# A change to a kernel

A Trainium2 kernel in raw Bass. Each change is traced through the code before it is run; then its result is given, and at the end why.

## The inputs

From the reference program:

~~~python
kernel_name = 'mk_xattn_ffn_d2_seqx_r4_f7cb9f'
~~~

The reference program's inputs, by name, type and shape:

~~~text
x: float32 [16, 128, 512]
ctx_2048: float32 [16, 128, 512]
mask_BxS2_bk0: bool [16, 128]
L0_xattn_decay: float32 []
L0_xattn_W_in: float32 [512, 512]
L0_xattn_b_in: float32 [512]
L0_xattn_W_out: float32 [512, 512]
L0_xattn_b_out: float32 [512]
L0_xattn_gamma: float32 [512]
L0_xattn_beta: float32 [512]
L0_ffn_w_gate: float32 [2048, 512]
L0_ffn_w_up: float32 [2048, 512]
L0_ffn_w_down: float32 [512, 2048]
L0_ffn_ln_weight: float32 [2048]
L1_ffn_gate_w: float32 [8, 512]
L1_ffn_w_gate: float32 [8, 256, 512]
L1_ffn_w_up: float32 [8, 256, 512]
L1_ffn_w_down: float32 [8, 512, 256]
L1_ffn_sh_gate: float32 [512, 512]
L1_ffn_sh_up: float32 [512, 512]
L1_ffn_sh_down: float32 [512, 512]
L1_ffn_se_gate_w: float32 [1, 512]
~~~

## The kernel

This version passes the check below. Parts that the changes do not touch are left out, as marked.

~~~python
from contextlib import ExitStack
import numpy as np
import concourse.bass as bass
from concourse import mybir
ALU = mybir.AluOpType
ACT = mybir.ActivationFunctionType
AX = mybir.AxisListType
F32 = mybir.dt.float32
BF16 = mybir.dt.bfloat16
F16 = mybir.dt.float16
U8 = mybir.dt.uint8
U32 = mybir.dt.uint32
P = 128
MAGIC = 1.5 * 2.0 ** 23
LN_EPS = 1e-5
# ... lines 16 to 18 left out
WSCALE = 64.0
MASKED = -1e30
def pipelined(eng, body, tiles):
    body(0, 0, True, False, False)
    body(1, 1, True, True, False)
    with eng.Fori(0, (tiles - 2) // 2) as i:
        for j in range(2):
            body(i * 2 + 2 + j, j, True, True, True)
    if tiles % 2:
# ... lines 28 to 33 stand in the diff
    with eng.Fori(0, (tiles - 2) // 2) as i:
        for j in range(2):
            body(i * 2 + 2 + j, j)
    if tiles % 2:
        body(tiles - 1, 0)
def model_kernel(nc, x, ctx_in, ctxT_in, mask, decay, w_inT, b_in, w_outT, b_out, gamma, beta,
                 f_gateT, f_upT, f_downT, ln_weight, routerT, e_gateT, e_upT, e_downT,
                 s_gateT, s_upT, s_downT, se_gateT, out):
    B, S, D = x.shape
    T = B * S // P
    DC = D // P
    I = f_gateT.shape[1]
    IC = I // P
    NE, _, H = e_gateT.shape
    HC = H // P
    NSH = s_gateT.shape[1] // H
    NBLK = 2 * T + NE - 1
    CH = 512
    NCH = I // CH
    RAW = DC * 2 * H + HC * D
    ATT_SCALE = float(D) ** -0.5
    assert S == P and D == CH and T % 2 == 0
    es = ExitStack()
    with es:
        def sb(name, shape, dt):
            return es.enter_context(nc.sbuf_tensor(name, shape, dt))
        def sem(name):
            return es.enter_context(nc.semaphore(name))
        x_sb = sb("x_sb", [P, T, D], F32)
        big = sb("big", [P, 28672], F32)
# ... lines 64 to 66 left out
        reg_c = sb("reg_c", [P, 8192], F32)
        reg_x = sb("reg_x", [P, DC * T * P], BF16)
        pair = sb("pair", [P, 2 * D], F32)
        gamma_b, beta_b = pair[:, 0:D], pair[:, D:2 * D]
        extra = sb("extra", [P, 1296], F32)
# ... lines 72 to 74 left out
        ident = sb("ident", [P, P], F32)
        small = sb("small", [P, 960], F32)
        cols = [0]
        def tiny(n):
            cols[0] += n
            assert cols[0] <= 960
            return small[:, cols[0] - n:cols[0]]
        ctx_sb = reg_a[:].rearrange("p (t d) -> p t d", t=T)
# ... lines 83 to 109 left out
        junk = reg_b[:, 3072:3072 + I // 2].bitcast(BF16)
        abs_part = tiny(3 * DC)
# ... lines 112 to 118 stand in the diff
        tmp16 = tiny(T)
        rstd = tiny(T)
        neg_half = tiny(T)
# ... lines 122 to 129 left out
        rlim = tiny(2)
        rrec = tiny(2)
# ... lines 132 to 144 stand in the diff
        ve1 = tiny(2)
        rs1 = tiny(2)
        nmax = tiny(2)
# ... lines 148 to 160 stand in the diff
        rt_raw = extra[:, 1152:1152 + DC * (NE + 1)].rearrange("p (c e) -> p c e", c=DC)
        rt_hi = extra[:, 1190:1208].bitcast(F16).rearrange("p (c e) -> p c e", c=DC)
        rt_lo = extra[:, 1208:1226].bitcast(F16).rearrange("p (c e) -> p c e", c=DC)
        TE = T * NE
        routed_h = extra[:, 1228:1228 + TE // 2].bitcast(BF16)
        cmp_row = extra[0:1, 0:NBLK * NE].rearrange("p (n e) -> p n e", n=NBLK)
        def routing(n):
            return extra[:, TE * n:TE * (n + 1)].rearrange("p (t e) -> p t e", t=T)
        logit, first, second, cand, scr, iota8 = [routing(n) for n in range(6)]
        carry, before = routing(6), routing(7)
        m1, m2, least1, least2, w1, w2, sgate = [tiny(T) for _ in range(7)]
        e_pair = tiny(2 * T).rearrange("p (k t) -> p k t", k=2)
# ... lines 173 to 181 left out
        expert_f = xq[:, 0, 4 * NBLK:6 * NBLK].bitcast(F32)
        tokens_of = tiny(NBLK).bitcast(U32)
        expert_of = tiny(NBLK).bitcast(U32)
        token_now = tiny(2).bitcast(U32)
        GT = CH // P
        NG = T // GT
        sg_s = pair[:].rearrange("p (s n) -> p s n", s=2)
        hT_s = [v.bitcast(F16).rearrange("p (k c n) -> p k c n", k=2, c=HC) for v in (tail, last_x)]
        xg = extra[:, 0:1024].bitcast(F16).rearrange("p (s n) -> p s n", s=2)
        xgT = tail.bitcast(F16).rearrange("p (s n) -> p s n", s=2)
        sg_r = pair[:, 0:2 * H].rearrange("p (s n) -> p s n", s=2)
# ... lines 193 to 199 stand in the diff
        x_landed = sem("x_landed")
        rows_landed = sem("rows_landed")
# ... lines 202 to 204 left out
        raw_landed = [sem(f"raw{i}_landed") for i in range(3)]
# ... lines 206 to 247 left out
        mask_landed = sem("mask_landed")
        ctx2_landed = sem("ctx2_landed")
        dve_c = sem("dve_c")
        ve_done = sem("ve_done")
        rs_done = sem("rs_done")
        xh_done = sem("xh_done")
        xh_tr = sem("xh_tr")
        xhT_done = sem("xhT_done")
        score_mm = sem("score_mm")
        nmax_done = sem("nmax_done")
        prob_done = sem("prob_done")
        prob_tr = sem("prob_tr")
        probT_done = sem("probT_done")
        read_mm = sem("read_mm")
        x3_done = sem("x3_done")
        rt_landed = sem("rt_landed")
        rt_done = sem("rt_done")
        iota_done = sem("iota_done")
        dve_d = sem("dve_d")
        vd_done = sem("vd_done")
        rd_done = sem("rd_done")
        xn_done = sem("xn_done")
        xn_tr = sem("xn_tr")
        xnT_done = sem("xnT_done")
        logit_mm = sem("logit_mm")
# ... lines 273 to 279 stand in the diff
        hot_done = sem("hot_done")
        rank_mm = sem("rank_mm")
# ... lines 282 to 286 left out
        experts_known = sem("experts_known")
# ... lines 288 to 295 left out
        xg_tr = sem("xg_tr")
        xgT_hi = sem("xgT_hi")
        xgT_lo = sem("xgT_lo")
        hr_hi = sem("hr_hi")
        hr_lo = sem("hr_lo")
        hT_done = sem("hT_done")
# ... lines 302 to 305 left out
        w_hi_done = sem("w_hi_done")
        w_lo_done = sem("w_lo_done")
        gu_mm = sem("gu_mm")
        silu_d = sem("silu_d")
        hd_done = sem("hd_done")
        hd_tr = sem("hd_tr")
        dn_mm = sem("dn_mm")
        acc_done = sem("acc_done")
# ... lines 314 to 319 stand in the diff
        table = nc.dram_tensor("token_table", [P * NBLK, 1], U32).ap()
        y_dram = nc.dram_tensor("expert_rows", [NBLK * P, D], F32).ap()
# ... lines 322 to 324 left out
        ctxT_v = ctxT_in.rearrange("b (c p) m -> p c b m", p=P)
# ... lines 326 to 330 left out
        flat_raw = [reg_b, reg_c, reg_a]
        def alone(eng):
# ... lines 333 to 343 stand in the diff
        def _(sp):
            for v, r in ((b_in, b_in_row), (b_out, b_out_row)):
                sp.dma_start(r, v.rearrange("(a n) -> a n", a=1)).then_inc(rows_landed, 16)
            sp.dma_start(decay_row, decay).then_inc(rows_landed, 16)
            sp.dma_start(ctx_sb, ctx_v).then_inc(ctx_landed, 16)
# ... lines 349 to 351 left out
            sp.dma_start(w_in_sb, w_inT.rearrange("(c p) e -> p c e", p=P)).then_inc(win_landed, 16)
            sp.dma_start(w_out_sb, w_outT.rearrange("(c p) e -> p c e", p=P)).then_inc(win_landed, 16)
            for v, r in ((gamma, gamma_b), (beta, beta_b)):
                sp.dma_start(r[:], v.partition_broadcast(P)).then_inc(vec_landed, 16)
            sp.dma_start(raw_sb[0], raw_v[0]).then_inc(raw_landed[0], 16)
            sp.dma_start(raw_sb[1], raw_v[1]).then_inc(raw_landed[1], 16)
            sp.wait_ge(cbar_mm, 1)
            sp.dma_start(raw_sb[2], raw_v[2]).then_inc(raw_landed[2], 16)
# ... lines 360 to 405 stand in the diff
            by_pairs(sp, store_rows, NBLK)
            for g in range(NG):
                sp.wait_ge(acc_done, T + (g + 1) * GT)
                sp.dma_start(out_v[:, g * GT:(g + 1) * GT, :], x_sb[:, g * GT:(g + 1) * GT, :]).then_inc(stored, 16)
            sp.wait_ge(stored, 16 * NG)
        @block.gpsimd
        def _(pool):
            pool.memset(ident[:], 0.0).then_inc(consts_ready, 1)
# ... lines 414 to 435 left out
            with pool.Fori(0, T // 2) as i:
                for j in range(2):
# ... lines 438 to 444 left out
                    alone(pool)
                    pool.tensor_scalar(ms[:, j:j + 1], sumsq[:, j:j + 1], 1.0 / I, RMS_EPS, ALU.mult, ALU.add)\
                        .then_inc(ms_done, 1)
# ... lines 448 to 458 stand in the diff
            pool.iota(iota_n, pattern=[[1, NBLK]], base=0, channel_multiplier=0,
# ... lines 460 to 463 left out
            pool.memset(ones_h, 1.0).then_inc(iota_done, 1)
# ... lines 465 to 475 stand in the diff
                for t in range(T):
                    pool.indirect_dma_start(table, bass.IndirectOffsetOnAxis(place_u[:, a, t:t + 1], 0),
                                            token_id[:, t:t + 1], None).then_inc(table_written, 16)
            pool.wait_ge(table_landed, 16)
            pool.wait_ge(experts_known, 1)
            for j in range(2):
                pool.wait_ge(xn_stored[j], T // 2 * 16)
# ... lines 483 to 503 left out
        def _(act):
# ... lines 505 to 527 left out
            def ffn(t, j, now, back1, back2):
# ... lines 529 to 541 left out
                if back1:
                    act.wait_ge(s_h_done, t)
                    act.activation(hl_buf[:, 1 - j, :], hl_buf[:, 1 - j, :], ACT.Copy, bias=MAGIC,
                                   scale=s_h[:, 1 - j:2 - j]).then_inc(hs_done, 1)
                silu(3)
                if now:
                    act.wait_ge(h_done, t * NCH + NCH + 2)
# ... lines 549 to 585 stand in the diff
            act.activation(e_pair, e_pair, ACT.Exp).then_inc(eexp_done, 1)
            def shared(v):
                for g in range(NG):
                    for c in range(HC):
                        m = (v * NG + g) * HC + c
# ... lines 591 to 593 left out
                        act.activation(sg_s[:, m % 2, :], bank[m % 2], ACT.Silu, scale=1.0 / WSCALE).then_inc(s_silu, 1)
# ... lines 595 to 601 left out
            for j in range(2):
                act.wait_ge(xn_stored[j], T // 2 * 16)
            shared(0)
            act.sem_inc(y_ready, 2)
            def routed(t, j, now, back1, back2):
                b = 1 - j
                if isinstance(t, int) and t == 1:
                    act.wait_ge(s_down_mm, T)
                    for n in range((NE + 1) * NPC, (NE + 2) * NPC):
                        split_high(n)
# ... lines 612 to 622 stand in the diff
                        act.wait_ge(y_stored[j], slot_count(t - 2))
                    act.activation(y_out[:, j, :], bank[4 + j], ACT.Copy).then_inc(y_ready, 1)
            pipelined(act, routed, NBLK)
# ... lines 626 to 629 left out
        def _(pe):
# ... lines 631 to 674 left out
            def ffn(t, j, now, back1, back2):
# ... lines 676 to 688 left out
                if back2:
                    pe.wait_ge(hq_done, t + 1)
                    for half, sem_h in ((0, hqT_a), (1, hqT_b)):
                        for c in range(IC // 2):
                            k = half * IC // 2 + c
                            last = pe.transpose(bank[4 + half].bitcast(BF16)[:, c * P:(c + 1) * P],
# ... lines 695 to 697 left out
                if back2:
# ... lines 699 to 702 left out
                    for k in range(IC):
                        last = pe.matmul(bank[6 + j], hqT[:, k, :], wq_down[:, k, :],
                                         start=(k == 0), stop=(k == IC - 1))
                    last.then_inc(down_mm, 1)
# ... lines 707 to 753 stand in the diff
            def shared_down(v, g, dn):
                for k in range(GT):
                    n = (v * NG + g) * GT + k
                    if n >= 2:
                        pe.wait_ge(acc_done, n - 1)
                    if k == 0:
                        pe.wait_ge(s_hi, (v * NG + g + 1) * HC)
                        pe.wait_ge(s_lo, (v * NG + g + 1) * HC)
                    i = 0
                    for part, ww in ((0, 0), (0, 1), (1, 0)):
                        for c in range(HC):
                            last = pe.matmul(bank[4 + n % 2], hT_s[g % 2][:, part, c, k * P:(k + 1) * P],
                                             dn[ww][:, c, :], start=(i == 0), stop=(i == 3 * HC - 1))
# ... lines 767 to 773 stand in the diff
                        m = (v * NG + g) * HC + c
                        if m >= 2:
                            pe.wait_ge(s_hid, m - 1)
                        for x_or_y, at, done in ((0, 0, s_gate_mm), (2, H, s_up_mm)):
                            i = 0
                            for part, ww in ((0, 0), (0, 1), (1, 0)):
                                for k in range(DC):
                                    last = pe.matmul(bank[x_or_y + m % 2],
# ... lines 782 to 789 left out
            def weights_of(e):
                w = w_all[:, e, :] if isinstance(e, int) else w_all[:, bass.ds(e, 1), :].rearrange("p a w -> p (a w)")
                gu = [w[:, p * RAW:p * RAW + DC * 2 * H].rearrange("p (c i) -> p c i", c=DC) for p in range(2)]
                dn = [w[:, p * RAW + DC * 2 * H:(p + 1) * RAW].rearrange("p (c o) -> p c o", c=HC) for p in range(2)]
                return gu, dn
            pe.wait_ge(xnT_done, T)
            shared(0)
            pe.wait_ge(w_lo_done, (NE + 1) * NPC)
            pe.wait_ge(experts_known, 1)
            pe.wait_ge(acc_done, T)
# ... lines 800 to 808 stand in the diff
                        pe.wait_ge(hd_done, t - 2)
                    n = 0
                    for part, ww in ((0, 0), (0, 1), (1, 0)):
                        if part == 1:
                            pe.wait_ge(xgT_lo, t)
                        for c in range(DC):
                            at = (part * DC + c) * P
                            last = pe.matmul(bank[b], xgT[:, b, at:at + P], gu[ww][:, c, :],
# ... lines 817 to 853 left out
        def _(dve):
            dve.sem_inc(h_done, 2)
            dve.sem_inc(hq_done, 2)
            def tile(buf, t):
                return buf[:, bass.ds(t, 1), :].rearrange("p a d -> p (a d)")
# ... lines 859 to 984 left out
            def ffn(t, j, now, back1, back2):
# ... lines 986 to 1017 left out
                if back1:
                    dve.wait_ge(hs_done, t)
                    dve.tensor_scalar(hq, hl_buf[:, b, :], MAGIC, None, ALU.subtract).then_inc(hq_done, 1)
                if back2:
                    dve.wait_ge(down_mm, t - 1)
# ... lines 1023 to 1089 stand in the diff
            n = 2 * T
            dve.wait_ge(logit_done, 2 * T)
            dve.wait_ge(iota_done, 1)
            def wide(v):
                return v.unsqueeze(2).to_broadcast([P, T, NE])
            def step(ins):
                ins.then_inc(dve_d, 1)
# ... lines 1097 to 1170 left out
            dve.wait_ge(dve_d, n + 5)
            step(dve.scalar_tensor_tensor(place, place, 1.0 - NBLK * P, slot, ALU.mult, ALU.add))
            dve.wait_ge(dve_d, n + 6)
            dve.tensor_copy(place_u, place).then_inc(place_done, 1)
            n += 6
            step(dve.tensor_tensor(cmp_row, iota_n[0:1, :].unsqueeze(2).to_broadcast([1, NBLK, NE]),
                                   ends[0:1, :].unsqueeze(1).to_broadcast([1, NBLK, NE]), ALU.is_ge))
# ... lines 1178 to 1184 stand in the diff
                    t = g * GT + k
                    m = v * T + t
# ... lines 1187 to 1189 left out
                    dve.scalar_tensor_tensor(x_sb[:, t, :], bank[4 + m % 2], sgate[:, t:t + 1], x_sb[:, t, :],
                                             ALU.mult, ALU.add).then_inc(acc_done, 1)
            def routed_sum(t):
                for a, w in ((0, w1), (1, w2)):
                    i = 2 * t + a
                    dve.wait_ge(ya_landed[i % (2 * NPC)], 16 * (i // (2 * NPC) + 1))
                    if a:
                        dve.wait_ge(ya_used, i)
                    dve.scalar_tensor_tensor(x_sb[:, t, :], ya[:, i % (2 * NPC), :], w[:, t:t + 1], x_sb[:, t, :],
                                             ALU.mult, ALU.add).then_inc(ya_used, 1)
            def shared(v):
# ... lines 1201 to 1206 stand in the diff
                                                 ALU.mult, ALU.mult).then_inc(s_hid, 1)
                        dve.wait_ge(s_hi, m + 1)
                        dve.tensor_tensor(hT_s[g % 2][:, 1, c, :], sg_s[:, m % 2, :], hT_s[g % 2][:, 0, c, :],
                                          ALU.subtract).then_inc(s_lo, 1)
                        if v == 0:
                            for k in range(NPC):
# ... lines 1213 to 1221 stand in the diff
                b = 1 - j
# ... lines 1223 to 1242 stand in the diff
           L0_xattn_gamma, L0_xattn_beta, L0_ffn_w_gate, L0_ffn_w_up, L0_ffn_w_down, L0_ffn_ln_weight, L1_ffn_gate_w,
           L1_ffn_w_gate, L1_ffn_w_up, L1_ffn_w_down, L1_ffn_sh_gate, L1_ffn_sh_up, L1_ffn_sh_down, L1_ffn_se_gate_w):
# ... lines 1245 to 1269 left out
~~~

## The check

Each version is built for the chip and then run in the instruction-level simulator with its race detector on. The run must end, and the outputs must be finite and agree with the reference within bounds. A version can fail by a data race, a semaphore race, a deadlock, NaN or inf, wrong values, a read of memory that it has not written, or a refusal by the build. The simulator fills memory that was never written with NaN and refuses most reads of bytes that still belong to an earlier tile. The race detector takes semaphore waits and drains, with what follows from them, as order. Queue order serves between TensorE's matmuls and transposes, except in the row-tile case below; on another engine it does not order a compute instruction's write after an earlier compute instruction's read, whatever the distance. It also counts as data races, when nothing orders them, two engines on one PSUM bank and 32-partition quadrant, reads included; two matmuls from different row tiles of one tiling mode into one bank and quadrant; and two Pool instructions in which different Q7 cores both read or both write the same 16 partitions, the cores being counted from each operand's start partition. A wait on an engine's compute instruction covers its earlier compute instructions. Most reads of SBUF or PSUM bytes last written under another tensor's name are refused, padding included.

## Change 1, to the kernel above

~~~diff
--- before.py
+++ after.py
@@ -28,6 +28,15 @@
         body(tiles - 1, 0, True, True, True)
     body(tiles, tiles % 2, False, True, True)
     body(tiles + 1, (tiles + 1) % 2, False, False, True)
+def staged(eng, body, tiles, depth):
+    head = depth + depth % 2
+    for n in range(head):
+        body(n, n % 2, lambda k: n - k >= 0)
+    with eng.Fori(0, (tiles - head) // 2) as i:
+        for j in range(2):
+            body(i * 2 + (head + j), j, lambda k: True)
+    for n in range(tiles, tiles + depth):
+        body(n, n % 2, lambda k: n - k < tiles)
 def by_pairs(eng, body, tiles):
     body(0, 0)
     body(1, 1)
@@ -112,7 +121,8 @@
         wabs = tiny(3)
         wmean = tiny(3)
         wscale = tiny(3)
-        stats = tiny(6 * T).rearrange("p (t s) -> p t s", s=6)
+        stats_flat = tiny(6 * T)
+        stats = stats_flat.rearrange("p (t s) -> p t s", s=6)
         mean2 = tiny(T)
         mean = tiny(T)
         vpe = tiny(T)
@@ -132,13 +142,14 @@
         s_h = tiny(2)
         dq_h = tiny(2)
         ctxT_sb = reg_b[:].rearrange("p (c n) -> p c n", c=DC)
-        mask_sb = reg_x[:, 0:T * P // 2].bitcast(U8)
-        negb = reg_x[:, 1024:1024 + 2 * T * P].bitcast(F32).rearrange("p (t m) -> p t m", t=T)
+        mask_sb = extra[:, 0:T * P // 4].bitcast(U8)
+        negb = reg_x[:, 0:2 * T * P].bitcast(F32).rearrange("p (t m) -> p t m", t=T)
         xh = pair[:].rearrange("p (s d) -> p s d", s=2)
-        xhT = reg_c[:, 1024:2048].rearrange("p (s d) -> p s d", s=2)
-        smx = reg_c[:, 2048:2304].rearrange("p (s d) -> p s d", s=2)
-        prob = reg_c[:, 2304:2560].rearrange("p (s d) -> p s d", s=2)
-        probT = reg_c[:, 2560:2816].rearrange("p (s d) -> p s d", s=2)
+        xhT = big[:, 0:1024].rearrange("p (s d) -> p s d", s=2)
+        xn = big[:, 1024:2048].rearrange("p (s d) -> p s d", s=2)
+        smx = big[:, 2048:2304].rearrange("p (s d) -> p s d", s=2)
+        prob = big[:, 2304:2560].rearrange("p (s d) -> p s d", s=2)
+        probT = big[:, 2560:2816].rearrange("p (s d) -> p s d", s=2)
         valid = tiny(T)
         st1 = tiny(12).rearrange("p (s k) -> p s k", s=2)
         mv = tiny(4).rearrange("p (s k) -> p s k", s=2)
@@ -148,13 +159,17 @@
         rsum = tiny(2)
         rv = tiny(2)
         rv2 = tiny(2)
+        st2 = stats_flat[:, 0:12].rearrange("p (s k) -> p s k", s=2)
+        mv2 = stats_flat[:, 12:16].rearrange("p (s k) -> p s k", s=2)
+        ve2 = stats_flat[:, 16:18]
+        rs2 = stats_flat[:, 18:20]
         xnT = reg_c[:].bitcast(F16).rearrange("p (c n) -> p c n", c=2 * DC)
         tail = big[:, 9 * RAW:9 * RAW + 1024]
-        xhl = tail.bitcast(F16).rearrange("p (s n) -> p s n", s=2)
         RS = 1024
         NPC = RAW // RS
-        stage = reg_x[:, 0:2 * NPC * RS].bitcast(F32).rearrange("p (s w) -> p s w", s=NPC)
+        stage = reg_x[:, 0:2 * RAW].bitcast(F32)
         last_x = reg_x[:, 2 * NPC * RS:2 * NPC * RS + 2048].bitcast(F32)
+        xhl = last_x.bitcast(F16).rearrange("p (s n) -> p s n", s=2)
         w_all = big[:, 0:(NE + 1) * RAW].bitcast(F16).rearrange("p (e w) -> p e w", e=NE + 1)
         lower_h = extra[:, 1024:1024 + P // 2].bitcast(BF16)
         ones_h = extra[:, 1088:1088 + P // 2].bitcast(BF16)
@@ -193,7 +208,7 @@
         h_hl = pair[:, 2 * H:4 * H].bitcast(F16).rearrange("p (s n) -> p s n", s=2)
         hT_r = xq
         y_out = last_x.rearrange("p (s n) -> p s n", s=2)
-        ya = stage[:].rearrange("p s w -> p (s w)").rearrange("p (s n) -> p s n", n=D)
+        ya = stage.rearrange("p (s n) -> p s n", n=D)
         psum = es.enter_context(nc.psum_tensor("psum", [P, 8 * CH], F32))
         bank = [psum[:, i * CH:(i + 1) * CH] for i in range(8)]
         consts_ready = sem("consts_ready")
@@ -273,7 +288,8 @@
         edif_done = sem("edif_done")
         eexp_done = sem("eexp_done")
         weights_done = sem("weights_done")
-        w_landed = [sem(f"w{i}_landed") for i in range(NPC)]
+        w_landed = [sem(f"w{i}_landed") for i in range(NE + 2)]
+        ctxT_landed = [sem(f"ctxT{i}_landed") for i in range(4)]
         xhl_hi_done = sem("xhl_hi_done")
         xhl_done = sem("xhl_done")
         xn_stored = [sem(f"xn{i}_stored") for i in range(2)]
@@ -314,6 +330,7 @@
         stored = sem("stored")
         lnw_landed = sem("lnw_landed")
         smx_done = sem("smx_done")
+        mask_done = sem("mask_done")
         rv_done = sem("rv_done")
         logit_done = sem("logit_done")
         xn_dram = nc.dram_tensor("xn_rows", [T * P, 2 * D], F16).ap()
@@ -333,11 +350,14 @@
             eng.nop(nofuse=True)
         def slot_count(t):
             return (t // 2) * 16
+        def raw_unit(u):
+            return big[:, (u + 1) * RAW:(u + 2) * RAW] if u < NE else stage
         def piece_of(n, part):
             u, k = divmod(n, NPC)
-            e = u - 1 if 1 <= u <= NE else NE
             at = part * RAW + k * RS
-            return w_all[:, e, at:at + RS]
+            return w_all[:, u % (NE + 1), at:at + RS]
+        def raw_piece_of(n):
+            return raw_unit(n // NPC)[:, n % NPC * RS:(n % NPC + 1) * RS]
         def raw_piece(m, c):
             return flat_raw[m][:, c * 4 * CH:(c + 1) * 4 * CH]
         @block.sync
@@ -360,46 +380,42 @@
             sp.wait_ge(wq_done, 3)
             sp.dma_start(lnw_b, ln_weight.partition_broadcast(P)).then_inc(lnw_landed, 16)
             sp.dma_start(ctx_sb, ctx_v).then_inc(ctx2_landed, 16)
+            sp.dma_start(mask_sb, mask.partition_broadcast(P)).then_inc(mask_landed, 16)
             sp.wait_ge(x2_done, T)
-            for c in range(DC):
-                sp.dma_start(ctxT_sb[:, c, :].rearrange("p (b m) -> p b m", b=T), ctxT_v[:, c]).then_inc(ctx2_landed, 16)
-            sp.dma_start(mask_sb, mask.partition_broadcast(P)).then_inc(mask_landed, 16)
+            for q in range(4):
+                for c in range(DC):
+                    sp.dma_start(ctxT_sb[:, c, :].rearrange("p (b m) -> p b m", b=T)[:, q * T // 4:(q + 1) * T // 4, :],
+                                 ctxT_v[:, c, q * T // 4:(q + 1) * T // 4, :]).then_inc(ctxT_landed[q], 16)
             with nc.allow_non_contiguous_dma(reason="router columns are narrow"):
                 sp.dma_start(rt_raw[:, :, 0:NE], routerT.rearrange("(c p) e -> p c e", p=P)).then_inc(rt_landed, 16)
                 sp.dma_start(rt_raw[:, :, NE:NE + 1], se_gateT.rearrange("(c p) e -> p c e", p=P)).then_inc(rt_landed, 16)
             sp.wait_ge(iota_done, 3)
             sp.dma_start(table.rearrange("(p n) a -> p (n a)", n=NBLK), zeros).then_inc(table_cleared, 16)
-            def load_weights(n):
-                u, k = divmod(n, NPC)
-                s = n % NPC
-                if n >= NPC:
-                    sp.wait_ge(w_lo_done, n - NPC + 1)
+            def load_weights(u):
                 if 1 <= u <= NE:
                     gate_w, up_w, down_w = e_gateT[u - 1], e_upT[u - 1], e_downT[u - 1]
                 else:
                     v = u // NE
                     gate_w, up_w, down_w = [s_gateT[:, v * H:(v + 1) * H], s_upT[:, v * H:(v + 1) * H],
                                             s_downT[v * H:(v + 1) * H, :]]
-                if k < NPC - 1:
-                    pieces = stage[:, s, :].rearrange("p (c g i) -> p c g i", c=2, g=2)
-                    for g, w in ((0, gate_w), (1, up_w)):
-                        sp.dma_start(pieces[:, :, g, :], w[k * 2 * P:(k + 1) * 2 * P, :]
-                                     .rearrange("(c p) i -> p c i", p=P)).then_inc(w_landed[s], 16)
-                else:
-                    sp.dma_start(stage[:, s, :].rearrange("p (c o) -> p c o", c=HC),
-                                 down_w.rearrange("(c p) o -> p c o", p=P)).then_inc(w_landed[s], 32)
-            sp.wait_ge(x3_done, T)
-            for n in range(NPC):
-                load_weights(n)
+                raw = raw_unit(u)
+                gu = raw[:, 0:DC * 2 * H].rearrange("p (c g i) -> p c g i", c=DC, g=2)
+                for g, w in ((0, gate_w), (1, up_w)):
+                    sp.dma_start(gu[:, :, g, :], w.rearrange("(c p) i -> p c i", p=P)).then_inc(w_landed[u], 16)
+                sp.dma_start(raw[:, DC * 2 * H:].rearrange("p (c o) -> p c o", c=HC),
+                             down_w.rearrange("(c p) o -> p c o", p=P)).then_inc(w_landed[u], 16)
+            for u in range(3):
+                load_weights(u)
             for t in range(T):
                 sp.wait_ge(xhl_done, t + 1)
                 sp.dma_start(xn_dram[t * P:(t + 1) * P, :], xhl[:, t % 2, :]).then_inc(xn_stored[t % 2], 16)
-            for n in range(NPC, (NE + 1) * NPC):
-                load_weights(n)
+            sp.wait_ge(x3_done, T)
+            for u in range(3, NE + 1):
+                load_weights(u)
             sp.wait_ge(table_written, 2 * T * 16)
             sp.dma_start(tokens_of, table.rearrange("(p n) a -> p (n a)", n=NBLK)).then_inc(table_landed, 16)
-            for n in range((NE + 1) * NPC, (NE + 2) * NPC):
-                load_weights(n)
+            sp.wait_ge(w_lo_done, (NE + 1) * NPC)
+            load_weights(NE + 1)
             def store_rows(n, j):
                 sp.wait_ge(y_ready, n + 3)
                 sp.dma_start(y_dram[bass.ds(n * P, P), :], y_out[:, j, :]).then_inc(y_stored[j], 16)
@@ -448,11 +464,6 @@
                     pool.wait_ge(ms_done, t + 1)
                     pool.tensor_tensor(rinv[:, j:j + 1], ms[:, j:j + 1], neg_half[:, 0:1], ALU.pow)\
                         .then_inc(rinv_done, 1)
-            with pool.Fori(0, T // 2) as i:
-                for j in range(2):
-                    pool.wait_ge(ve_done, i * 2 + j + 1)
-                    pool.tensor_tensor(rs1[:, j:j + 1], ve1[:, j:j + 1], neg_half[:, 0:1], ALU.pow)\
-                        .then_inc(rs_done, 1)
             pool.wait_ge(x2_done, T)
             pool.iota(iota8, pattern=[[0, T], [1, NE]], base=0, channel_multiplier=0,
                       allow_small_or_imprecise_dtypes=True).then_inc(iota_done, 1)
@@ -465,11 +476,17 @@
             pool.wait_ge(iota_done, 6)
             pool.affine_select(out=lower_h, in_=lower_h, compare_op=ALU.is_gt, fill=0.0, base=0,
                                pattern=[[1, P]], channel_multiplier=-1).then_inc(iota_done, 1)
-            with pool.Fori(0, T // 2) as i:
-                for j in range(2):
-                    pool.wait_ge(vd_done, i * 2 + j + 1)
-                    pool.tensor_tensor(rs1[:, j:j + 1], ve1[:, j:j + 1], neg_half[:, 0:1], ALU.pow)\
-                        .then_inc(rd_done, 1)
+            def attend(n, j, on):
+                if on(0):
+                    pool.wait_ge(ve_done, n + 1)
+                    pool.tensor_tensor(rs1[:, j:j + 1], ve1[:, j:j + 1], neg_half[:, 0:1], ALU.pow).then_inc(rs_done, 1)
+                b = 1 - j
+                if on(3):
+                    pool.wait_ge(vd_done, n - 2)
+                    pool.tensor_tensor(rs2[:, b:b + 1], ve2[:, b:b + 1], neg_half[:, 0:1], ALU.pow).then_inc(rd_done, 1)
+                    pool.wait_ge(xhl_hi_done, n - 2)
+                    pool.tensor_tensor(xhl[:, b, D:2 * D], xn[:, b, :], xhl[:, b, 0:D], ALU.subtract).then_inc(xhl_done, 1)
+            staged(pool, attend, T, 5)
             pool.wait_ge(table_cleared, 16)
             pool.wait_ge(place_done, 1)
             for a in range(2):
@@ -549,37 +566,39 @@
                     act.activation(junk, h_buf[:, j, :], ACT.Square,
                                    accum_out=sumsq[:, j:j + 1]).then_inc(sq_done, 1)
             pipelined(act, ffn, T)
-            def attend(t, j, now, back1, back2):
-                if now:
-                    act.wait_ge(xh_tr, t + 1)
-                    act.activation(xhT[:, j, :], bank[j], ACT.Copy).then_inc(xhT_done, 1)
-                if back1:
-                    act.wait_ge(nmax_done, t)
-                    act.activation(prob[:, 1 - j, :], smx[:, 1 - j, :], ACT.Exp, bias=nmax[:, 1 - j:2 - j],
-                                   accum_out=rsum[:, 1 - j:2 - j]).then_inc(prob_done, 1)
-                    act.wait_ge(prob_tr, t)
-                    act.activation(probT[:, 1 - j, :], bank[5 - j][:, 0:P], ACT.Copy).then_inc(probT_done, 1)
-            pipelined(act, attend, T)
             act.wait_ge(rt_landed, 32)
             act.activation(rt_hi, rt_raw, ACT.Copy, scale=WSCALE).then_inc(rt_done, 1)
-            def route(t, j, now, back1, back2):
+            def attend(n, j, on):
                 b = 1 - j
-                if now:
-                    act.wait_ge(xn_done, t + 1)
-                    if not isinstance(t, int) or t >= 2:
-                        act.wait_ge(xn_tr, t - 1)
-                        act.wait_ge(xn_stored[j], slot_count(t))
-                    act.activation(xhl[:, j, 0:D], xh[:, j, :], ACT.Copy).then_inc(xhl_hi_done, 1)
-                if back1:
-                    act.wait_ge(xn_tr, t)
+                if on(1):
+                    act.wait_ge(xh_tr, n)
+                    act.activation(xhT[:, b, :], bank[7 * b], ACT.Copy).then_inc(xhT_done, 1)
+                if on(2):
+                    act.wait_ge(prob_tr, n - 1)
+                    act.activation(probT[:, j, :], bank[2][:, 0:P], ACT.Copy).then_inc(probT_done, 1)
+                if on(4):
+                    act.wait_ge(xn_tr, n - 3)
                     alone(act)
-                    act.activation(xnT[:, :, bass.ds((t - 1) * P, P)],
-                                   bank[b].bitcast(F16).rearrange("p (c n) -> p c n", c=2 * DC),
+                    act.activation(xnT[:, :, bass.ds((n - 4) * P, P)],
+                                   bank[5].bitcast(F16).rearrange("p (c n) -> p c n", c=2 * DC),
                                    ACT.Copy).then_inc(xnT_done, 1)
-            pipelined(act, route, T)
+                if on(3):
+                    act.wait_ge(xn_done, n - 2)
+                    if not isinstance(n, int) or n - 3 >= 2:
+                        act.wait_ge(xn_tr, n - 4)
+                        act.wait_ge(xn_stored[b], (n - 3) // 2 * 16)
+                    act.activation(xhl[:, b, 0:D], xn[:, b, :], ACT.Copy).then_inc(xhl_hi_done, 1)
+                if on(1):
+                    act.wait_ge(nmax_done, n)
+                    act.activation(prob[:, b, :], smx[:, b, :], ACT.Exp, bias=nmax[:, b:b + 1],
+                                   accum_out=rsum[:, b:b + 1]).then_inc(prob_done, 1)
+            staged(act, attend, T, 5)
             def split_high(n):
-                act.wait_ge(w_landed[n % NPC], 32 * (n // NPC + 1))
-                act.activation(piece_of(n, 0), stage[:, n % NPC, :], ACT.Copy, scale=WSCALE).then_inc(w_hi_done, 1)
+                if n % NPC == 0:
+                    act.wait_ge(w_landed[n // NPC], 48)
+                    if n >= NPC:
+                        act.wait_ge(w_lo_done, n)
+                act.activation(piece_of(n, 0), raw_piece_of(n), ACT.Copy, scale=WSCALE).then_inc(w_hi_done, 1)
             for n in range(NPC):
                 split_high(n)
             act.wait_ge(edif_done, 1)
@@ -612,11 +631,12 @@
                 if back1:
                     act.wait_ge(gu_mm, t)
                     act.activation(sg_r[:, b, :], bank[b][:, 0:H], ACT.Silu, scale=1.0 / WSCALE).then_inc(silu_d, 1)
-                    act.wait_ge(hd_done, t)
-                    act.activation(h_hl[:, b, 0:H], sg_r[:, b, :], ACT.Copy).then_inc(hr_hi, 1)
                 if now:
                     act.wait_ge(xg_tr, t + 1)
                     act.activation(xgT[:, j, 0:D], bank[2].bitcast(F16)[:, 0:D], ACT.Copy).then_inc(xgT_hi, 1)
+                if back1:
+                    act.wait_ge(hd_done, t)
+                    act.activation(h_hl[:, b, 0:H], sg_r[:, b, :], ACT.Copy).then_inc(hr_hi, 1)
                 if back2:
                     act.wait_ge(dn_mm, t - 1)
                     if not isinstance(t, int) or t >= 4:
@@ -707,47 +727,50 @@
                 gate_up(2)
                 gate_up(3)
             pipelined(pe, ffn, T)
-            def attend(t, j, now, back1, back2):
-                if now:
-                    if isinstance(t, int) and t == 0:
-                        pe.wait_ge(ctx2_landed, 16 * (DC + 1))
-                    pe.wait_ge(xh_done, t + 1)
+            pe.wait_ge(rt_done, 2)
+            pe.wait_ge(ctx2_landed, 16)
+            pe.wait_ge(ctxT_landed[0], 16 * DC)
+            def attend(n, j, on):
+                b = 1 - j
+                if on(1):
+                    pe.wait_ge(xh_done, n)
                     for c in range(DC):
-                        last = pe.transpose(bank[j][:, c * P:(c + 1) * P], xh[:, j, c * P:(c + 1) * P], ident[:])
+                        last = pe.transpose(bank[7 * b][:, c * P:(c + 1) * P], xh[:, b, c * P:(c + 1) * P], ident[:])
                     last.then_inc(xh_tr, 1)
-                    pe.wait_ge(xhT_done, t + 1)
-                    for c in range(DC):
-                        last = pe.matmul(bank[2 + j][:, 0:P], xhT[:, j, c * P:(c + 1) * P],
-                                         ctxT_sb[:, c, bass.ds(t * P, P)], start=(c == 0), stop=(c == DC - 1))
-                    last.then_inc(score_mm, 1)
-                if back1:
-                    pe.wait_ge(prob_done, t)
-                    pe.transpose(bank[5 - j][:, 0:P], prob[:, 1 - j, :], ident[:]).then_inc(prob_tr, 1)
-                    pe.wait_ge(probT_done, t)
-                    pe.matmul(bank[7 - j], probT[:, 1 - j, :], ctx_sb[:, bass.ds(t - 1, 1), :]
-                              .rearrange("p a d -> p (a d)"), start=True, stop=True).then_inc(read_mm, 1)
-            pipelined(pe, attend, T)
-            pe.wait_ge(rt_done, 2)
-            def route(t, j, now, back1, back2):
-                if now:
-                    pe.wait_ge(xhl_hi_done, t + 1)
-                    pe.wait_ge(xhl_done, t + 1)
-                    if not isinstance(t, int) or t >= 2:
-                        pe.wait_ge(xnT_done, t - 1)
+                if on(2):
+                    pe.wait_ge(prob_done, n - 1)
+                    pe.transpose(bank[2][:, 0:P], prob[:, j, :], ident[:]).then_inc(prob_tr, 1)
+                if on(4):
+                    pe.wait_ge(xhl_done, n - 3)
                     for c in range(2 * DC):
-                        last = pe.transpose(bank[j].bitcast(F16)[:, c * P:(c + 1) * P],
+                        last = pe.transpose(bank[5].bitcast(F16)[:, c * P:(c + 1) * P],
                                             xhl[:, j, c * P:(c + 1) * P], ident16[:])
                     last.then_inc(xn_tr, 1)
-                if back1:
-                    pe.wait_ge(xnT_done, t)
-                    n = 0
+                if on(1):
+                    if isinstance(n, int) and n == T // 4 + 1:
+                        for q in range(1, 4):
+                            pe.wait_ge(ctxT_landed[q], 16 * DC)
+                    pe.wait_ge(xhT_done, n)
+                    for c in range(DC):
+                        last = pe.matmul(bank[1][:, 0:P], xhT[:, b, c * P:(c + 1) * P],
+                                         ctxT_sb[:, c, bass.ds((n - 1) * P, P)], start=(c == 0), stop=(c == DC - 1))
+                    last.then_inc(score_mm, 1)
+                if on(5):
+                    pe.wait_ge(xnT_done, n - 4)
+                    if not isinstance(n, int) or n > 5:
+                        pe.wait_ge(logit_done, n * 2 - 10)
+                    i = 0
                     for part, ww in ((0, rt_hi), (0, rt_lo), (1, rt_hi)):
                         for c in range(DC):
-                            last = pe.matmul(bank[3 - j][:, 0:NE + 1], xnT[:, part * DC + c, bass.ds((t - 1) * P, P)],
-                                             ww[:, c, :], start=(n == 0), stop=(n == 3 * DC - 1))
-                            n += 1
+                            last = pe.matmul(bank[6][:, 0:NE + 1], xnT[:, part * DC + c, bass.ds((n - 5) * P, P)],
+                                             ww[:, c, :], start=(i == 0), stop=(i == 3 * DC - 1))
+                            i += 1
                     last.then_inc(logit_mm, 1)
-            pipelined(pe, route, T)
+                if on(2):
+                    pe.wait_ge(probT_done, n - 1)
+                    pe.matmul(bank[3 + j], probT[:, j, :], ctx_sb[:, bass.ds(n - 2, 1), :]
+                              .rearrange("p a d -> p (a d)"), start=True, stop=True).then_inc(read_mm, 1)
+            staged(pe, attend, T, 5)
             pe.wait_ge(hot_done, 1)
             pe.matmul(bank[6][:, 0:TE], lower_h, routed_h, start=True, stop=True)
             pe.matmul(bank[7][:, 0:TE], ones_h, routed_h, start=True, stop=True).then_inc(rank_mm, 1)
@@ -767,7 +790,7 @@
                             i += 1
                     last.then_inc(s_down_mm, 1)
             def shared(v):
-                gu, dn = weights_of(NE)
+                gu, dn = weights_of(0)
                 pe.wait_ge(w_lo_done, NPC if v == 0 else (NE + 2) * NPC)
                 for g in range(NG):
                     for c in range(HC):
@@ -800,9 +823,9 @@
             def routed(t, j, now, back1, back2):
                 b = 1 - j
                 if back1:
-                    gu, _ = weights_of(pe.value_load(expert_of[0:1, bass.ds(t - 1, 1)], min_val=0, max_val=NE - 1))
+                    gu, _ = weights_of(pe.value_load(expert_of[0:1, bass.ds(t - 1, 1)], min_val=1, max_val=NE))
                 if back2:
-                    _, dn = weights_of(pe.value_load(expert_of[0:1, bass.ds(t - 2, 1)], min_val=0, max_val=NE - 1))
+                    _, dn = weights_of(pe.value_load(expert_of[0:1, bass.ds(t - 2, 1)], min_val=1, max_val=NE))
                 if back1:
                     pe.wait_ge(xgT_hi, t)
                     if not isinstance(t, int) or t >= 3:
@@ -1023,67 +1046,67 @@
                     dve.scalar_tensor_tensor(tile(x_sb, t - 2), bank[6 + j], dq_h[:, j:j + 1], tile(x_sb, t - 2),
                                              ALU.mult, ALU.add).then_inc(x2_done, 1)
             pipelined(dve, ffn, T)
-            dve.wait_ge(mask_landed, 16)
-            dve.tensor_reduce(valid, mask_sb.rearrange("p (t m) -> p t m", t=T), AX.X, ALU.max).then_inc(dve_c, 1)
-            dve.tensor_scalar(negb.rearrange("p t m -> p (t m)"), mask_sb, -1.0, -MASKED, ALU.add, ALU.mult)\
-               .then_inc(dve_c, 1)
-            dve.wait_ge(dve_c, 2)
             dve.wait_ge(x2_done, T)
-            def norm_start(t, j, k, chain, out_sem):
-                dve.bn_stats(st1[:, j, :], tile(x_sb, t)).then_inc(chain, 1)
+            def norm_start(t, st, mv, ve, chain, k, out_sem):
+                dve.bn_stats(st, tile(x_sb, t)).then_inc(chain, 1)
                 dve.wait_ge(chain, k + 1)
                 alone(dve)
-                dve.bn_aggr(mv[:, j, :], st1[:, j, :]).then_inc(chain, 1)
+                dve.bn_aggr(mv, st).then_inc(chain, 1)
                 dve.wait_ge(chain, k + 2)
-                dve.tensor_scalar(ve1[:, j:j + 1], mv[:, j, 1:2], LN_EPS, None, ALU.add).then_inc(out_sem, 1)
-            def attend(t, j, now, back1, back2):
+                dve.tensor_scalar(ve, mv[:, 1:2], LN_EPS, None, ALU.add).then_inc(out_sem, 1)
+            def attend(n, j, on):
                 b = 1 - j
-                if now:
-                    norm_start(t, j, t * 2 + 2, dve_c, ve_done)
-                if back1:
-                    dve.wait_ge(score_mm, t)
-                    dve.scalar_tensor_tensor(smx[:, b, :], bank[3 - j][:, 0:P], ATT_SCALE, tile(negb, t - 1),
+                if on(0):
+                    norm_start(n, st1[:, j, :], mv[:, j, :], ve1[:, j:j + 1], dve_c, n * 2, ve_done)
+                if on(3):
+                    dve.wait_ge(x3_done, n - 2)
+                    alone(dve)
+                    norm_start(n - 3, st2[:, b, :], mv2[:, b, :], ve2[:, b:b + 1], dve_d, (n - 3) * 2, vd_done)
+                if isinstance(n, int) and n == 0:
+                    dve.wait_ge(mask_landed, 16)
+                    dve.tensor_reduce(valid, mask_sb.rearrange("p (t m) -> p t m", t=T), AX.X, ALU.max)\
+                       .then_inc(mask_done, 1)
+                    dve.tensor_scalar(negb.rearrange("p t m -> p (t m)"), mask_sb, -1.0, -MASKED, ALU.add, ALU.mult)\
+                       .then_inc(mask_done, 1)
+                    dve.wait_ge(rt_done, 1)
+                    dve.scalar_tensor_tensor(rt_lo, rt_raw, WSCALE, rt_hi, ALU.mult, ALU.subtract).then_inc(rt_done, 1)
+                    dve.wait_ge(mask_done, 2)
+                if on(1):
+                    dve.wait_ge(score_mm, n)
+                    dve.scalar_tensor_tensor(smx[:, b, :], bank[1][:, 0:P], ATT_SCALE, tile(negb, n - 1),
                                              ALU.mult, ALU.add).then_inc(smx_done, 1)
-                    dve.wait_ge(smx_done, t)
+                    dve.wait_ge(smx_done, n)
                     dve.tensor_reduce(nmax[:, b:b + 1], smx[:, b, :], AX.X, ALU.max, negate=True)\
                        .then_inc(nmax_done, 1)
-                if back2:
-                    dve.wait_ge(read_mm, t - 1)
+                if on(3):
+                    dve.wait_ge(rd_done, n - 2)
+                    dve.tensor_scalar(xn[:, b, :], tile(x_sb, n - 3), mv2[:, b, 0:1], rs2[:, b:b + 1],
+                                      ALU.subtract, ALU.mult).then_inc(xn_done, 1)
+                if on(0):
+                    dve.wait_ge(rs_done, n + 1)
+                    dve.tensor_scalar(xh[:, j, :], tile(x_sb, n), mv[:, j, 0:1], rs1[:, j:j + 1],
+                                      ALU.subtract, ALU.mult).then_inc(xh_done, 1)
+                if on(2):
+                    dve.wait_ge(prob_done, n - 1)
                     dve.reciprocal(rv[:, j:j + 1], rsum[:, j:j + 1]).then_inc(rv_done, 1)
-                    dve.wait_ge(rv_done, (t - 2) * 2 + 1)
-                    dve.tensor_tensor(rv2[:, j:j + 1], rv[:, j:j + 1], valid[:, bass.ds(t - 2, 1)], ALU.mult)\
+                if on(5):
+                    dve.wait_ge(logit_mm, n - 4)
+                    dve.tensor_scalar(tile(logit, n - 5), bank[6][:, 0:NE], 1.0 / WSCALE, None, ALU.mult)\
+                       .then_inc(logit_done, 1)
+                    dve.tensor_scalar(e_pair[:, 1, bass.ds(n - 5, 1)], bank[6][:, NE:NE + 1], -1.0 / WSCALE,
+                                      None, ALU.mult).then_inc(logit_done, 1)
+                if on(2):
+                    dve.wait_ge(rv_done, n * 2 - 3)
+                    dve.tensor_tensor(rv2[:, j:j + 1], rv[:, j:j + 1], valid[:, bass.ds(n - 2, 1)], ALU.mult)\
                        .then_inc(rv_done, 1)
-                    dve.wait_ge(rv_done, (t - 2) * 2 + 2)
-                    dve.scalar_tensor_tensor(tile(x_sb, t - 2), bank[6 + j], rv2[:, j:j + 1], tile(x_sb, t - 2),
+                    dve.wait_ge(rv_done, n * 2 - 2)
+                    dve.wait_ge(read_mm, n - 1)
+                    dve.scalar_tensor_tensor(tile(x_sb, n - 2), bank[3 + j], rv2[:, j:j + 1], tile(x_sb, n - 2),
                                              ALU.mult, ALU.add).then_inc(x3_done, 1)
-                if now:
-                    dve.wait_ge(rs_done, t + 1)
-                    dve.tensor_scalar(xh[:, j, :], tile(x_sb, t), mv[:, j, 0:1], rs1[:, j:j + 1],
-                                      ALU.subtract, ALU.mult).then_inc(xh_done, 1)
-            pipelined(dve, attend, T)
-            dve.wait_ge(x3_done, T)
-            dve.wait_ge(rt_done, 1)
-            dve.scalar_tensor_tensor(rt_lo, rt_raw, WSCALE, rt_hi, ALU.mult, ALU.subtract).then_inc(rt_done, 1)
-            def route(t, j, now, back1, back2):
-                if now:
-                    norm_start(t, j, t * 2, dve_d, vd_done)
-                    dve.wait_ge(rd_done, t + 1)
-                    dve.tensor_scalar(xh[:, j, :], tile(x_sb, t), mv[:, j, 0:1], rs1[:, j:j + 1],
-                                      ALU.subtract, ALU.mult).then_inc(xn_done, 1)
-                if back2:
-                    dve.wait_ge(logit_mm, t - 1)
-                    dve.tensor_scalar(tile(logit, t - 2), bank[2 + j][:, 0:NE], 1.0 / WSCALE, None, ALU.mult)\
-                       .then_inc(logit_done, 1)
-                    dve.tensor_scalar(e_pair[:, 1, bass.ds(t - 2, 1)], bank[2 + j][:, NE:NE + 1], -1.0 / WSCALE,
-                                      None, ALU.mult).then_inc(logit_done, 1)
-                if now:
-                    dve.wait_ge(xhl_hi_done, t + 1)
-                    dve.tensor_tensor(xhl[:, j, D:2 * D], xh[:, j, :], xhl[:, j, 0:D], ALU.subtract)\
-                       .then_inc(xhl_done, 1)
-            pipelined(dve, route, T)
+            staged(dve, attend, T, 5)
             def split_low(n):
                 dve.wait_ge(w_hi_done, n + 1)
-                dve.scalar_tensor_tensor(piece_of(n, 1), stage[:, n % NPC, :], WSCALE, piece_of(n, 0),
+                dve.scalar_tensor_tensor(piece_of(n, 1), raw_piece_of(n), WSCALE, piece_of(n, 0),
                                          ALU.mult, ALU.subtract).then_inc(w_lo_done, 1)
             for n in range(NPC):
                 split_low(n)
@@ -1178,7 +1201,7 @@
             dve.wait_ge(dve_d, n + 1)
             step(dve.reduce_sum(expert_f[0:1, :], cmp_row, AX.X))
             dve.wait_ge(dve_d, n + 2)
-            dve.tensor_scalar(expert_of[0:1, :], expert_f[0:1, :], float(NE - 1), None, ALU.min).then_inc(experts_known, 1)
+            dve.tensor_scalar(expert_of[0:1, :], expert_f[0:1, :], float(NE - 1), 1.0, ALU.min, ALU.add).then_inc(experts_known, 1)
             n += 2
             def shared_sum(v, g):
                 for k in range(GT):
@@ -1201,6 +1224,9 @@
                 for g in range(NG):
                     for c in range(HC):
                         m = (v * NG + g) * HC + c
+                        if v and m > NG * HC:
+                            for k in range(2):
+                                routed_sum((m - NG * HC - 1) * 2 + k)
                         dve.wait_ge(s_up_mm, m + 1)
                         dve.wait_ge(s_silu, m + 1)
                         dve.scalar_tensor_tensor(sg_s[:, m % 2, :], bank[2 + m % 2], 1.0 / WSCALE, sg_s[:, m % 2, :],
@@ -1213,9 +1239,9 @@
                                 split_low(NPC + (g * HC + c) * NPC + k)
                         if c == 0 and g:
                             shared_sum(v, g - 1)
-                    if v:
-                        for k in range(GT):
-                            routed_sum(g * GT + k)
+                if v:
+                    routed_sum(T - 2)
+                    routed_sum(T - 1)
                 shared_sum(v, NG - 1)
             shared(0)
             def routed(t, j, now, back1, back2):
@@ -1223,20 +1249,21 @@
                 if isinstance(t, int) and t == 1:
                     for m in range((NE + 1) * NPC, (NE + 2) * NPC):
                         split_low(m)
+                if back2:
+                    dve.wait_ge(hd_tr, t - 1)
+                    dve.tensor_copy(hT_r[:].bitcast(F16)[:, j, :], bank[6 + j].bitcast(F16)[:, 0:2 * H])\
+                       .then_inc(hT_done, 1)
                 if back1:
                     dve.wait_ge(silu_d, t)
                     dve.scalar_tensor_tensor(sg_r[:, b, :], bank[b][:, H:2 * H], 1.0 / WSCALE, sg_r[:, b, :],
                                              ALU.mult, ALU.mult).then_inc(hd_done, 1)
+                if now:
+                    dve.wait_ge(xg_tr, t + 1)
+                    dve.tensor_copy(xgT[:, j, D:2 * D], bank[3].bitcast(F16)[:, 0:D]).then_inc(xgT_lo, 1)
+                if back1:
                     dve.wait_ge(hr_hi, t)
                     dve.tensor_tensor(h_hl[:, b, H:2 * H], sg_r[:, b, :], h_hl[:, b, 0:H], ALU.subtract)\
                        .then_inc(hr_lo, 1)
-                if now:
-                    dve.wait_ge(xg_tr, t + 1)
-                    dve.tensor_copy(xgT[:, j, D:2 * D], bank[3].bitcast(F16)[:, 0:D]).then_inc(xgT_lo, 1)
-                if back2:
-                    dve.wait_ge(hd_tr, t - 1)
-                    dve.tensor_copy(hT_r[:].bitcast(F16)[:, j, :], bank[6 + j].bitcast(F16)[:, 0:2 * H])\
-                       .then_inc(hT_done, 1)
             pipelined(dve, routed, NBLK)
             shared(1)
 def kernel(x, ctx_2048, mask_BxS2_bk0, L0_xattn_decay, L0_xattn_W_in, L0_xattn_b_in, L0_xattn_W_out, L0_xattn_b_out,
~~~

### Trace

1. Hunks in diff order.
   - `staged` is added: depth 5, head 6, a `Fori`, then a tail.
   - `stats_flat` names the statistics columns; `st2`, `mv2`, `ve2`, `rs2` reuse its columns 0:20.
   - `mask_sb` goes to `extra`, and `negb` to the start of `reg_x`. `xhT`, `xn`, `smx`, `prob`, `probT` go to `big[0:2816]`.
   - `stage` becomes one unit of RAW floats, `xhl` sits in `last_x`, and `ya` is a view of `stage`.
   - `w_landed` has one semaphore per unit; `ctxT_landed[4]` and `mask_done` are new.
   - `raw_unit`, `piece_of` and `raw_piece_of` change the weight slots.
   - SP loads whole units and stores `xn` rows before `x3_done`.
   - Pool, ACT, PE and DVE each merge attend and route into one `staged` body, on banks 0, 7, 1, 2, 3/4, 5, 6.
   - `weights_of(0)` serves the shared expert, and `expert_of` gains 1.
   - The ACT and DVE `routed` bodies are reordered, and `routed_sum` is spread over shared(1).

2. Sizes. `big` is 28672 and `tail` starts at 9*RAW with 1024 columns, so RAW = 3072. With D = 512 this gives H = 256, HC = 2, NPC = 3, NE = 8. `reg_x` as 4*T*128 bf16 must hold 6144 + 2048 = 8192, so T = 16. `negb` takes 4096 bf16 (bytes 0:8192), `stage` bytes 0:12288, `last_x` bytes 12288:16384. `mask_sb` takes 512 floats = 2048 U8 = T*P. `st2` to `rs2` use 20 of 96 columns. All views fit.

3. `staged`: n = 0..5 in the head, (16-6)//2 = 5 trips for n = 6..15, and a tail 16..20. Stage k runs tile n-k. Stage 5 covers n = 5..20, tiles 0..15. Each stage runs 16 times, and the lambdas are called within their own iteration. Counts close.

4. Does one iteration deadlock? At n = 8, DVE issues the norm of tile 8 and waits `x3_done` 6, given by its own iteration 7. It then waits `score_mm` 8. PE 8 needs `xh_done` 8 (DVE 7), `prob_done` 7 (ACT 7), and `xhl_done` 5 (Pool 7, from ACT 7's hi copy). It then needs `xhT_done` 8, ACT 8's first instruction. ACT 8 needs `prob_tr` 7 and `xn_tr` 5, both issued by PE before its score wait, then `xn_done` 6. DVE gives that after `score_mm` 8 and `rd_done` 6. Pool 8 gives `rd_done` before it waits `xhl_hi_done`. `logit_mm` 4 needs `xnT_done` 4 (ACT 7) and `logit_done` 6 (DVE 7). `read_mm` 7 needs `probT_done` 7, which ACT 8 can give. No cycle; at n = 20 only stage 5 remains and its inputs exist.

5. Bank reuse.
   - Bank 5 has a single buffer, and PE transposes tile n-4 before its own `xnT_done` wait in that iteration. Can this overrun ACT's read of tile n-5? PE waits `xhl_done, n - 3`; Pool waited for `xhl_hi_done` of tile n-4, and ACT issued that in iteration n-1 after its `on(4)` copy of tile n-5. A wait on an engine's compute instruction covers its earlier compute instructions, so it is ordered. At n = 19 it holds through ACT 18.
   - Bank 1: `prob_done, n - 1` precedes the score of tile n-1 and implies that DVE read tile n-2.
   - Bank 2: `probT_done` was waited in the previous iteration.
   - Bank 3+j: `prob_done` of tile n-2 implies DVE's `smx` in n-1, later than the `x3` of tile n-4 in n-2.
   - Banks 0/7: `xhT_done` of the previous tile. Bank 6: `logit_done, n * 2 - 10` is two per earlier tile.
   - Engines use a bank only in these ordered turns, so no collision is visible.

6. SBUF reuse. `xn[b]` is rewritten after two tiles; DVE first waits `rd_done, n - 2`, a Pool instruction later than Pool's subtraction of tile n-5, which itself waited for ACT's read. `mv2` and `rv2` reads are covered by the `x3_done` wait; `rs2` by `vd_done`. `mv[:, j]` is reread by the `xh` instruction of n-2, covered through `score_mm` n-1. `smx` is covered by `prob_done, n - 1` at the previous iteration, `rsum` by `nmax_done`, and `prob` and `probT` by `prob_tr`. `xh[j]` is rewritten after `score_mm` n, past the transposes of tile n-2. `x_sb` of tile n-2 was read by `xh` long before, by the same chain.

7. `xhl[b]`: ACT waits `xn_tr, n - 4` and `xn_stored[b], (n - 3) // 2 * 16`. For n = 7, tile 4, slot 0: 32, stores of tiles 0 and 2. For n = 8, tile 5, slot 1: 32, tiles 1 and 3. Each slot has one store in flight, so no count is ambiguous. Pool's low half follows `xhl_hi_done`. Its operands are SBUF only, which suits the lack of a PSUM port in the Trainium skill's "GPSIMD Engine Reference". Both operands start at partition 0, so each core stays in its own 16 partitions.

8. Mask and ctxT. DVE waits `mask_landed`, writes `valid` and `negb`, then waits `mask_done` 2. `logit` overlays the mask bytes only at n = 5; `iota8` is at 640, past 512. `ctxT_landed[q]` reaches 64; PE waits quarter 0 first and the rest at n = 5, exactly when tile 4 is read. `rt_done` is raised by ACT, then DVE; PE waits 2. The mask is now loaded before `x2_done`; what else lives in `extra[0:512]` during the ffn is in left-out lines, and this remains open.

9. Weights. Raw unit u is at slot u+1 and its split goes to slot u. Units 0 to 2 load into `big[3072:12288]` during attention, clear of 0:2816. Does splitting unit u overwrite raw unit u-1? ACT waits `w_lo_done, n` at each unit start, so both reads ended. Unit 8's raw goes to `stage` after `x3_done` T, past the last `negb` read. Unit 9 waits `w_lo_done` 27 and goes to slot 0 after `s_down_mm` T. `w_landed` gets three increments of 16 = 48, all awaited, as the DMA page of the Trainium skill demands the full count. Splitting unit 0 over `xhT`/`xn` follows `xn_tr` 16, which covers PE, and through `xhl_done` Pool. DVE's low half follows `w_hi_done`, after ACT's last `smx` read.

10. Indices. Expert u-1 sits in slot u; `expert_of` is min 7 plus 1, so 1..8, matching the `value_load` bounds. The shared units 0 and 9 both give `% 9 == 0`, matching `weights_of(0)`. The raw layout (c g i), then (c o), equals the slices in `weights_of`.

11. `routed`. DVE now waits `hd_tr, t - 1` first; the `hr_lo` it needs came from DVE t-1. `xgT` follows `xg_tr, t + 1`, past PE's reads of tile t-2. `sg_r[b]` is rewritten after `gu_mm, t`, which PE issues after `xgT_lo` t, so DVE t-2 is over. `h_hl` rests on `hd_tr` waited one iteration earlier. PE's tail order is left out, but no printed wait there needs DVE's later work.

12. shared(1). Before relative m = 1..7, `routed_sum` handles tiles 0..13, then 14 and 15. `shared_sum(1, 0)` at relative m = 2 comes after tiles 0..3; m = 4 after 0..7; m = 6 after 0..11; the last after 15. The old routed-before-shared order per tile holds, as do the `ya_used` counts.

13. Forecast. No printed line fails. The riskiest new access is PE's transposes into the single bank 5, closed by ACT placing `on(4)` before `on(3)` with the `xhl_done, n - 3` wait. Residual doubt is the unseen owner of `extra[0:512]` and the unseen PE tail. A pass is expected.

Verdict before the run: it passes the check (chance of passing: 82 in 100).

### Result

The version passed the check.

## Why change 1 passed

A near version failed with a data race:

~~~text
PsumBankConflict: PSUM bank conflict (core 0): PE WRITE(psum) and the earlier DVE READ(psum) both use PSUM bank 6, partitions 0-31, and nothing orders them: the earlier instruction is DVE instruction #495 and engine PE is only synchronized with DVE instructions through #492.
Prior Instruction I-4347 : DVE TensorScalarPtr out=[dt.float32@small_set+722:[[960, 128], [1, 1]]] in=[dt.float32@psum_set+3080:[[4096, 128], [1, 1]], -0.015625] op0=AluOpType.mult reverse0=False op1=AluOpType.bypass reverse1=False apply_transpose=False is_tensor_scalar_addr=False is_scalar_tensor_tensor=False is_tensor_tensor_scan=False negate_second_output=False  update:S[logit_done]++1
[cut]
~~~

From that version to this one:

~~~diff
--- before.py
+++ after.py
@@ -758,4 +758,6 @@
                 if on(5):
                     pe.wait_ge(xnT_done, n - 4)
+                    if not isinstance(n, int) or n > 5:
+                        pe.wait_ge(logit_done, n * 2 - 10)
                     i = 0
                     for part, ww in ((0, rt_hi), (0, rt_lo), (1, rt_hi)):
@@ -1059,4 +1061,5 @@
                 if on(3):
                     dve.wait_ge(x3_done, n - 2)
+                    alone(dve)
                     norm_start(n - 3, st2[:, b, :], mv2[:, b, :], ve2[:, b:b + 1], dve_d, (n - 3) * 2, vd_done)
                 if isinstance(n, int) and n == 0:
@@ -1085,4 +1088,5 @@
                                       ALU.subtract, ALU.mult).then_inc(xh_done, 1)
                 if on(2):
+                    dve.wait_ge(prob_done, n - 1)
                     dve.reciprocal(rv[:, j:j + 1], rsum[:, j:j + 1]).then_inc(rv_done, 1)
                 if on(5):
~~~

PSUM bank 6 is the easiest place to break. It now holds every tile's router logits with no second buffer, where the old `route` used `bank[3 - j]`. DVE reads it twice per tile, into `logit` and then into `e_pair`, with two `logit_done` increments. In iteration n, PE must see the reads of tiles 0 to n-6, which is 2(n-5) increments. `pe.wait_ge(logit_done, n * 2 - 10)` asks for exactly that.

The near version lacked this wait. Its message shows a DVE read at `psum_set+3080`. That is 6*512 + 8, column `NE` of bank 6, so the read is the `e_pair` one, #495. PE was synchronized only through #492. That is likely the `xh` instruction, which stands before both logit reads and reaches PE through `xh_done`. The message is cut after the DVE side; the PE writer is likely the next `bank[6][:, 0:NE + 1]` matmul.

The deciding rule is that two engines on one bank and quadrant need an order. The check states it, the message applies it, and the PSUM page of the Trainium skill calls such an overlap a hardware error.

Of the other differing lines, `dve.wait_ge(prob_done, n - 1)` matters at n = 17, where `on(1)` is off and no `score_mm` wait orders the `rsum` read. What that line or `alone(dve)` alone prevents was not run.

The trace in hindsight. Step 5 decided it: "Bank 6: `logit_done, n * 2 - 10` is two per earlier tile" is the order the near version lacked, though closed in one clause. 

Step 13 ranked the single bank 5 as riskiest. That bank is ordered as stated, while the near version's run broke on bank 6. Step 6 does not test the `rsum` read that `prob_done, n - 1` guards at n = 17, and no step treats `alone(dve)`.

Step 8 left the earlier owner of `extra[0:512]` open, and step 11 rested partly on the left-out PE tail. The pass settles both for this check; it settles nothing about the chip.

To carry over. When a pipeline merge turns a double-buffered PSUM bank into a single one, count the last reader's increments per tile and check that the next PE write waits for all of them, or for something that follows them, not only for an earlier instruction of that engine. Check the tail trips too, where a stage that supplied an order is switched off.
